# A change to a kernel

A Trainium2 kernel in Tile for eight cores. Each change is traced through the code before it is run; then its result is given, and at the end why.

## The inputs

From the reference program:

~~~python
kernel_name = 'mk_adaln_d2_jaxref_r8_6ee58f'
~~~

The reference program's inputs, by name, type and shape, before any split over the cores:

~~~text
L0_attn_x_bld: bfloat16 [32, 256, 128]
L0_attn_Wq: bfloat16 [128, 16, 64]
L0_attn_Wkv_down: bfloat16 [128, 32]
L0_attn_Wk_up: bfloat16 [32, 16, 64]
L0_attn_Wv_up: bfloat16 [32, 16, 64]
L0_attn_Wout: bfloat16 [16, 64, 128]
L0_ffn_sg_w: bfloat16 [256, 128]
L0_ffn_su_w: bfloat16 [256, 128]
L0_ffn_sd_w: bfloat16 [128, 256]
L0_ffn_router_w: bfloat16 [8, 128]
L0_ffn_routing_bias: bfloat16 [8]
L0_ffn_wg: bfloat16 [8, 256, 128]
L0_ffn_wu: bfloat16 [8, 256, 128]
L0_ffn_wd: bfloat16 [8, 128, 256]
L0_c: bfloat16 [32, 128]
L0_wmod: bfloat16 [128, 768]
L1_attn_W_z: bfloat16 [128, 128]
L1_attn_W_params: bfloat16 [96, 128]
L1_attn_conv_w: bfloat16 [128, 1, 4]
L1_attn_W_dt: bfloat16 [128, 64]
L1_attn_b_dt: bfloat16 [128]
L1_attn_A_log: bfloat16 [128, 16]
L1_attn_D: bfloat16 [128]
L1_attn_W_out: bfloat16 [128, 128]
L1_ffn_W_r: bfloat16 [128, 128]
L1_ffn_W_k: bfloat16 [128, 128]
L1_ffn_W_v: bfloat16 [128, 128]
L1_ffn_mu_r: bfloat16 [128]
L1_ffn_mu_k: bfloat16 [128]
L1_c: bfloat16 [32, 128]
L1_wmod: bfloat16 [128, 768]
~~~

## The kernel

This version passes the check below.

~~~python
import contextlib
import math
import concourse.bass as bass
import concourse.tile as tile
from concourse import mybir
F32, F16, BF16 = mybir.dt.float32, mybir.dt.float16, mybir.dt.bfloat16
AF = mybir.ActivationFunctionType
ALU = mybir.AluOpType
AX = mybir.AxisListType
NB = 4
T = 256
NT = NB * T
ALL = [list(range(8))]
LIMIT = 75.0
def input_shard_spec():
    b = ("core_a", "core_b", "hbm")
    return {
        "L0_attn_x_bld": (b, None, None),
        "L0_c": (b, None),
        "L1_c": (b, None),
    }
def kernel(tc, ins, outs):
    nc = tc.nc
    ins = {k: v[:] for k, v in ins.items()}
    out = outs[0][:]
    V, S, G, PE, SP = nc.vector, nc.scalar, nc.gpsimd, nc.tensor, nc.sync
    with tc.tile_pool(name="const", bufs=1) as cp, \
         tc.tile_pool(name="work", bufs=2) as wp, \
         tc.tile_pool(name="ps1", bufs=2, space=bass.MemoryType.PSUM) as p1, \
         tc.tile_pool(name="ps2", bufs=2, space=bass.MemoryType.PSUM) as p2, \
         tc.tile_pool(name="psa", bufs=2, space=bass.MemoryType.PSUM) as pa, \
         tc.tile_pool(name="dram", bufs=1, space=bass.MemoryType.DRAM) as dp:
        p1state = {"n": 0, "only": None}
        def ps1(dt=F32):
            p1state["n"] += 1
            tag = p1state["only"] or "AB" + str(p1state["n"] % 2)
            return p1.tile([128, 512 if dt == F32 else 1024], dt, name="ps1", tag=tag, bufs=1)
        def psden():
            return p1.tile([128, 512], F32, name="psden", tag="AB1", bufs=1)
        def ps2(dt=F32):
            return p2.tile([128, 2, 512 if dt == F32 else 1024], dt, name="ps2", tag="ps2")
        def psa(dt=F32):
            return pa.tile([128, 512], dt, name="psa", tag="psa")
        def ct(shape, dt, name):
            return cp.tile(shape, dt, name=name)
        cT = ct([128, 8], BF16, "cT")
        xb = ct([128, 8, 128], BF16, "xb")
        xsrc = ins["L0_attn_x_bld"].rearrange("b (p t) d -> p b (t d)", t=2)
        xv = xb[:].rearrange("p (b t) d -> p b (t d)", t=2)
        with nc.allow_non_contiguous_dma(reason="tiny"):
            S.dma_start(out=cT[:, 0:4], in_=ins["L0_c"].rearrange("b d -> d b"))
            S.dma_start(out=cT[:, 4:8], in_=ins["L1_c"].rearrange("b d -> d b"))
        S.dma_start(out=xv[:, 0:2], in_=xsrc[:, 0:2])
        tc.keep_in_program_order(S.preload_act_table_set("natural_log_exp_and_others"))
        wkvd = ct([128, 32], BF16, "wkvd")
        wmod = [ct([128, 768], BF16, "wmod0"), ct([128, 768], BF16, "wmod1")]
        G.dma_start(out=wmod[0][:], in_=ins["L0_wmod"])
        G.dma_start(out=wmod[1][:], in_=ins["L1_wmod"])
        wout = ct([128, 8, 128], BF16, "wout")
        G.dma_start(out=wout[:], in_=ins["L0_attn_Wout"].rearrange("(g two) k o -> (two k) g o", two=2))
        def tr(name, src, shape):
            t = ct(shape, BF16, name)
            SP.dma_start_transpose(out=t[:], in_=src)
            return t
        wkT = tr("wkT", ins["L0_attn_Wk_up"].rearrange("c h k -> c (h k)"), [128, 8, 32])
        wqT = tr("wqT", ins["L0_attn_Wq"].rearrange("d h k -> d (h k)"), [128, 8, 128])
        SP.dma_start(out=wkvd[:], in_=ins["L0_attn_Wkv_down"])
        SP.dma_start(out=xv[:, 2:4], in_=xsrc[:, 2:4])
        wvT = tr("wvT", ins["L0_attn_Wv_up"].rearrange("c h k -> c (h k)"), [128, 8, 32])
        rwT = ct([128, 8], BF16, "rwT")
        rbias = ct([128, 8], BF16, "rbias")
        cw = ct([128, 4], BF16, "cw")
        wdt = ct([128, 64], BF16, "wdt")
        vecs = ct([128, 4], BF16, "vecs")
        alog = ct([128, 16], BF16, "alog")
        sgT = tr("sgT", ins["L0_ffn_sg_w"], [128, 256])
        suT = tr("suT", ins["L0_ffn_su_w"], [128, 256])
        sdT = tr("sdT", ins["L0_ffn_sd_w"], [128, 2, 128])
        with nc.allow_non_contiguous_dma(reason="tiny"):
            SP.dma_start(out=rwT[:], in_=ins["L0_ffn_router_w"].rearrange("e d -> d e"))
            SP.dma_start(out=rbias[:], in_=ins["L0_ffn_routing_bias"].partition_broadcast(128))
        wgT = tr("wgT", ins["L0_ffn_wg"].rearrange("e i h -> (e i) h"), [128, 2048])
        wuT = tr("wuT", ins["L0_ffn_wu"].rearrange("e i h -> (e i) h"), [128, 2048])
        wdT = tr("wdT", ins["L0_ffn_wd"].rearrange("e h i -> (e h) i"), [128, 2, 1024])
        with nc.allow_non_contiguous_dma(reason="tiny"):
            SP.dma_start(out=cw[:], in_=ins["L1_attn_conv_w"].rearrange("e o k -> e (o k)"))
            SP.dma_start(out=wdt[:], in_=ins["L1_attn_W_dt"])
            SP.dma_start(out=alog[:], in_=ins["L1_attn_A_log"])
            for i, k in enumerate(("L1_attn_b_dt", "L1_attn_D", "L1_ffn_mu_r", "L1_ffn_mu_k")):
                SP.dma_start(out=vecs[:, i:i + 1], in_=ins[k].rearrange("(d o) -> d o", o=1))
        wzT = tr("wzT", ins["L1_attn_W_z"], [128, 128])
        wpT = tr("wpT", ins["L1_attn_W_params"], [128, 96])
        woT = tr("woT", ins["L1_attn_W_out"], [128, 128])
        wrT = tr("wrT", ins["L1_ffn_W_r"], [128, 128])
        wkkT = tr("wkkT", ins["L1_ffn_W_k"], [128, 128])
        wvvT = tr("wvvT", ins["L1_ffn_W_v"], [128, 128])
        idf = ct([128, 128], F32, "idf")
        V.memset(idf[:], 0.0)
        G.affine_select(out=idf[:], in_=idf[:], compare_op=ALU.not_equal, fill=1.0, base=0,
                        pattern=[[-1, 128]], channel_multiplier=1)
        idh = ct([128, 128], F16, "idh")
        V.memset(idh[:], 0.0)
        G.affine_select(out=idh[:], in_=idh[:], compare_op=ALU.not_equal, fill=1.0, base=0,
                        pattern=[[-1, 128]], channel_multiplier=1)
        oh = ct([128, 4, 32], BF16, "oh")
        V.memset(oh[:], 0.0)
        V.memset(oh[:, 0, 8:32], 1.0)
        for g in range(4):
            V.memset(oh[:, g, g:g + 5:4], 1.0)
        sel = ct([128, 4, 4, 32], BF16, "sel")
        G.memset(sel[:], 0.0)
        for o in (0, -4):
            G.affine_select(out=sel[:], in_=sel[:], compare_op=ALU.not_equal, fill=1.0, base=o,
                            pattern=[[-1, 4], [-32, 4], [0, 32]], channel_multiplier=1)
        nlo = ct([128, 1], F32, "nlo")
        nlo16 = ct([128, 4, 4], F32, "nlo16")
        G.memset(nlo16[:], 0.0)
        G.affine_select(out=nlo16[:], in_=nlo16[:], compare_op=ALU.not_equal, fill=1.0, base=0,
                        pattern=[[-1, 4], [-32, 4]], channel_multiplier=1)
        V.reduce_sum(out=nlo[:], in_=nlo16[:].rearrange("p a b -> p (a b)"), axis=AX.X)
        V.tensor_scalar_add(out=nlo[:], in0=nlo[:], scalar1=-1.0)
        ebase = ct([128, 8], F32, "ebase")
        V.memset(ebase[:], math.e)
        mhalf = ct([128, 4], F32, "mhalf")
        V.memset(mhalf[:], -0.5)
        cf = ct([128, 8], F32, "cf")
        V.tensor_copy(out=cf[:], in_=cT[:])
        th = ct([128, 8], F32, "th")
        S.activation(out=th[:], in_=cf[:], func=AF.Exp, scale=-1.0)
        sc = ct([128, 8], F32, "sc")
        V.tensor_scalar_add(out=th[:], in0=th[:], scalar1=1.0)
        V.reciprocal(out=th[:], in_=th[:])
        V.tensor_tensor(out=sc[:], in0=cf[:], in1=th[:], op=ALU.mult)
        sc3 = ct([128, 2, 3, 4], BF16, "sc3")
        scv = sc[:].rearrange("p (l b) -> p l b", l=2)
        for k in range(3):
            V.tensor_copy(out=sc3[:, :, k, :], in_=scv)
            if k < 2:
                V.tensor_tensor(out=scv, in0=scv, in1=sc3[:, :, k, :], op=ALU.subtract)
        mod = ct([128, 2, 6, 4], F32, "mod")
        pm = ps1()
        for l in range(2):
            for j in range(6):
                o = (l * 6 + j) * 12
                PE.matmul(pm[:, o:o + 12], lhsT=wmod[l][:, j * 128:(j + 1) * 128],
                          rhs=sc3[:, l].rearrange("p k b -> p (k b)"), start=True, stop=True)
        V.reduce_sum(out=mod[:].rearrange("p l j b -> p (l j) b"), in_=pm[:, 0:144].rearrange("p (lj k b) -> p lj b k", k=3, b=4), axis=AX.X)
        modv = mod[:].rearrange("p l (h j) b -> p j (l h) b", j=3)
        V.tensor_scalar_add(out=modv[:, 1], in0=modv[:, 1], scalar1=1.0)
        gate = ct([128, 4, 4, 128], F32, "gate")
        def gates():
            sg = ct([128, 4, 4], F32, "sg")
            V.tensor_scalar(out=sg[:], in0=modv[:, 2], scalar1=0.0, scalar2=2.0, op0=ALU.is_ge, op1=ALU.mult)
            V.tensor_scalar_add(out=sg[:], in0=sg[:], scalar1=-1.0)
            V.tensor_tensor(out=modv[:, 2], in0=modv[:, 2], in1=sg[:], op=ALU.mult)
            V.tensor_scalar_max(out=modv[:, 2], in0=modv[:, 2], scalar1=0.25)
            V.tensor_tensor(out=modv[:, 2], in0=modv[:, 2], in1=sg[:], op=ALU.mult)
            gm = ct([128, 4, 4], F32, "gm")
            gscr = dp.tile([4, 4, 128], F32, name="gscr")
            V.tensor_copy(out=gm[:], in_=modv[:, 2])
            V.tensor_scalar_mul(out=gm[:, 3], in0=gm[:, 3], scalar1=0.5)
            with nc.allow_non_contiguous_dma(reason="tiny"):
                SP.dma_start(out=gscr[:].rearrange("g b d -> d (g b)"), in_=gm[:].rearrange("p g b -> p (g b)"))
            for gi in range(4):
                SP.dma_start(out=gate[:, gi], in_=gscr[gi].partition_broadcast(128))
        wqk = ct([128, 4, 128], F16, "wqk")
        pq = ps2()
        for s_ in range(16):
            g, r = s_ // 4, s_ % 4
            o, j = 64 * (g // 2), (g % 2) * 4 + r
            PE.matmul(pq[:, g // 2, (s_ % 8) * 32:(s_ % 8) * 32 + 32], lhsT=wqT[o:o + 64, j, :], rhs=wkT[o:o + 64, j, :],
                      start=True, stop=True)
        S.mul(out=wqk[:].rearrange("p (a g) m -> p a (g m)", a=2), in_=pq[:, :, 0:256], mul=0.125)
        wkv4 = ct([128, 4, 32], BF16, "wkv4")
        G.tensor_copy(out=wkv4[:], in_=wkvd[:].unsqueeze(1).broadcast_to([128, 4, 32]))
        w2 = ct([128, 4, 128], F16, "w2")
        def make_w2():
            pw = ps2()
            for s_ in range(16):
                g, r = s_ // 4, s_ % 4
                o, j = 64 * (g // 2), (g % 2) * 4 + r
                PE.matmul(pw[32 * r:32 * r + 32, g // 2, (g % 2) * 128:(g % 2) * 128 + 128], lhsT=wvT[o:o + 64, j, :], rhs=wout[o:o + 64, j, :],
                          start=True, stop=True)
            S.copy(out=w2[:].rearrange("p (a g) m -> p a (g m)", a=2), in_=pw[:, :, 0:256])
        x = ct([128, 8, 128], F32, "x")
        epst = ct([128, 1], F32, "epst")
        V.memset(epst[:], 1e-5)
        def ln(gr, src, dt=F16, act=False, ps=ps1):
            mv = wp.tile([128, 4, 2], F32, name="mv", tag="mv")
            for t in range(4):
                st = wp.tile([128, 6], F32, name="st", tag="st", bufs=4)
                V.bn_stats(out=st[:], in_=src[:, 4 * gr + t, :])
                V.bn_aggr(out=mv[:, t, :], in_=st[:])
            rs = wp.tile([128, 4], F32, name="rs", tag="rs")
            if act:
                S.activation(out=rs[:], in_=mv[:, :, 1], func=AF.Ln, bias=epst[:, 0:1])
                S.activation(out=rs[:], in_=rs[:], func=AF.Exp, scale=-0.5)
            else:
                G.tensor_scalar(out=rs[:], in0=mv[:, :, 1], scalar1=1e-5, scalar2=None, op0=ALU.add)
                G.tensor_tensor(out=rs[:], in0=rs[:], in1=mhalf[:], op=ALU.pow)
            xn = wp.tile([128, 4, 128], dt, name="xn", tag="xn" + str(dt), bufs=1 if dt == F32 else 2)
            for t in range(4):
                V.tensor_scalar(out=xn[:, t, :], in0=src[:, 4 * gr + t, :], scalar1=mv[:, t, 0:1],
                                scalar2=rs[:, t:t + 1], op0=ALU.subtract, op1=ALU.mult)
            def trans():
                pt = ps(dt)
                for t in range(4):
                    PE.transpose(out=pt[:, t * 128:(t + 1) * 128], in_=xn[:, t, :],
                                 identity=(idf if dt == F32 else idh)[:])
                return pt[:, 0:512]
            return trans
        def nat(ap):
            return ap.rearrange("d (p t) -> d t p", t=2)
        def tp(ap):
            return ap.rearrange("d (t p) -> d t p", t=2)
        def resid(gr, gi, ps, src):
            tmp = wp.tile([128, 2, 2, 128], F32, name="tmp", tag="tmp", bufs=1)
            xs = x[:, 4 * gr:4 * gr + 4, :].rearrange("p (b t) d -> p b t d", t=2)
            V.tensor_tensor(out=tmp[:], in0=ps.rearrange("p (b t d) -> p b t d", b=2, t=2),
                            in1=gate[:, gi, 2 * gr:2 * gr + 2].unsqueeze(2).broadcast_to([128, 2, 2, 128]), op=ALU.mult)
            V.tensor_tensor(out=x[:, 4 * gr:4 * gr + 4, :], in0=src[:, 4 * gr:4 * gr + 4, :],
                            in1=tmp[:].rearrange("p b t d -> p (b t) d"), op=ALU.add)
        h1 = ct([128, NT], F16, "h1")
        qz = ct([128, 2, 8, 2, 256], BF16, "qz")
        qzv = qz[:].rearrange("p g r b d -> p (g r b d)").bitcast(F16).rearrange("p (k g c) -> p k g c", k=2, g=4)
        qT, zT = qzv[:, 0], qzv[:, 1]
        latT = ct([128, NT], F16, "latT")
        lat = ct([128, 8, 32], F16, "lat")
        def q_of(gr, g):
            c0 = gr * 512
            pq = ps2()[:, 0, :] if gr == 0 and g % 2 else ps1()[:]
            PE.matmul(pq, lhsT=wqk[:, g, :], rhs=h1[:, c0:c0 + 512], start=True, stop=True)
            if gr == 0 and g == 0:
                S.copy(out=qT[:, g, c0:c0 + 512], in_=pq)
            else:
                V.tensor_copy(out=qT[:, g, c0:c0 + 512], in_=pq)
        def qk(gr):
            tr_ = ln(gr, xb, act=True)
            yield
            pt = tr_()
            yield
            for b in (2 * gr, 2 * gr + 1):
                c0 = b * T
                if gr or b == 1:
                    V.tensor_scalar(out=nat(h1[:, c0:c0 + T]), in0=tp(pt[:, (b % 2) * T:(b % 2) * T + T]), scalar1=mod[:, 0, 1, b:b + 1],
                                    scalar2=mod[:, 0, 0, b:b + 1], op0=ALU.mult, op1=ALU.add)
                else:
                    S.activation(out=nat(h1[:, c0:c0 + T]), in_=tp(pt[:, (b % 2) * T:(b % 2) * T + T]), func=AF.Identity,
                                 scale=mod[:, 0, 1, b:b + 1], bias=mod[:, 0, 0, b:b + 1])
            yield
            c0 = gr * 512
            pl = ps1()
            PE.matmul(pl[:], lhsT=wkv4[:].rearrange("p a c -> p (a c)"), rhs=h1[:, c0:c0 + 512], start=True, stop=True)
            V.tensor_copy(out=latT[:, c0:c0 + 512], in_=pl[:])
            yield
            q_of(gr, 0)
            yield
            pl = ps1()
            for t in range(4):
                PE.matmul(pl[:, 32 * t:32 * t + 32], lhsT=h1[:, c0 + 128 * t:c0 + 128 * t + 128], rhs=wkvd[:],
                          start=True, stop=True)
            V.tensor_copy(out=lat[:, 4 * gr:4 * gr + 4, :].rearrange("p a c -> p (a c)"), in_=pl[:, 0:128])
            yield
            for g in range(1, 4):
                q_of(gr, g)
                yield
        marks = {}
        def attn_out(b):
            c0 = b * T
            po = ps1()
            for t in range(2):
                for g in range(4):
                    PE.matmul(po[:, t * 128:t * 128 + 128], lhsT=zT[:, g, c0 + t * 128:c0 + t * 128 + 128], rhs=w2[:, g, :],
                              start=(g == 0), stop=(g == 3))
                if t == 0:
                    yield
            tmp = wp.tile([128, 2, 128], F32, name="tmpa", tag="tmp", bufs=1)
            V.tensor_tensor(out=tmp[:], in0=po[:, 0:256].rearrange("p (t d) -> p t d", t=2),
                            in1=gate[:, 0, b:b + 1].broadcast_to([128, 2, 128]), op=ALU.mult)
            V.tensor_tensor(out=x[:, 2 * b:2 * b + 2, :], in0=xb[:, 2 * b:2 * b + 2, :], in1=tmp[:], op=ALU.add)
            yield
        live, zds, zus, dens = {}, {}, {}, {}
        def attn_s(h):
            i, hh = h // 2, h % 2
            b, g = i // 4, i % 4
            c0 = b * T
            ps = ps2()
            for k in range(2):
                for j in range(2):
                    r = 32 * (hh * 2 + j)
                    if k == 0:
                        PE.matmul(ps[:, j, 0:256], lhsT=latT[r:r + 32, c0:c0 + 128], rhs=qT[r:r + 32, g, c0:c0 + T], start=True, stop=True)
                    else:
                        PE.matmul(ps[:, j, 256:384], lhsT=latT[r:r + 32, c0 + 128:c0 + 256], rhs=qT[r:r + 32, g, c0 + 128:c0 + T], start=True, stop=True)
            return ps
        def attn_e(h, ps):
            pp = wp.tile([128, 2, 512], BF16, name="pp", tag="pp", bufs=6)
            marks["e"] = S.activation(out=pp[:, :, 0:384], in_=ps[:, :, 0:384], func=AF.Exp)
            dg = pp[:].rearrange("p j (k q) -> p j k q", q=256)[:, :, :, 0:128]
            marks["sel"] = G.affine_select(out=dg, in_=dg, compare_op=ALU.is_ge, fill=0.0, base=0,
                                           pattern=[[0, 2], [0, 2], [1, 128]], channel_multiplier=-1)
            live.setdefault(h // 2, []).append(pp)
        def attn_pv(i, k):
            b, g = i // 4, i % 4
            if k == 0:
                if g == 0:
                    dens[b] = psden()
                ps, o = dens[b], 0
            else:
                if g % 2 == 0:
                    zds[b] = psa()
                    PE.matmul(zds[b][:], lhsT=xb[:, 0, :], rhs=xb[:, 0:4, :], start=True, stop=True)
                ps, o = zds[b], (g % 2) * 256
            for t in range(2):
                for r in range(4):
                    lh = lat[:, 2 * b + t, :] if k else oh[:, g, :]
                    src = live[i][r // 2][:, r % 2, 0:256] if t == 0 else live[i][r // 2][:, r % 2, 256:384]
                    if k:
                        PE.matmul(ps[32 * r:32 * r + 32, o + t * 128:o + 256], lhsT=lh, rhs=src, start=(t == 0), stop=(t == 1))
                    else:
                        PE.matmul(ps[32 * r:32 * r + 32, t * 128:256], lhsT=lh, rhs=src, start=(g == 0 and t == 0), stop=(g == 3 and t == 1),
                                  skip_group_check=True)
            if k and g % 2:
                zu = wp.tile([128, 2, 256], F32, name="zu", tag="zu", bufs=3)
                marks["zu"] = V.tensor_copy(out=zu[:].rearrange("p a q -> p (a q)"), in_=ps[:])
                zus[b, g // 2] = zu
            if k:
                live.pop(i)
        def norm(b):
            c0 = b * T
            rd = wp.tile([128, 256], F32, name="rd", tag="rd", bufs=1)
            S.activation(out=rd[:], in_=dens[b][:, 0:256], func=AF.Ln)
            marks["rd"] = S.activation(out=rd[:], in_=rd[:], func=AF.Exp, scale=-1.0)
            rh = wp.tile([128, 2, 256], BF16, name="rh", tag="rh", bufs=1)
            V.tensor_copy(out=rh[:, 0], in_=rd[:])
            V.scalar_tensor_tensor(out=rh[:, 1], in0=rh[:, 0], scalar=nlo[:, 0:1], in1=rd[:], op0=ALU.mult, op1=ALU.add)
            yield
            yield
            yield
            for a in range(2):
                pr = ps1()
                for g in range(2):
                    PE.matmul(pr[:, g * 256:g * 256 + 256], lhsT=sel[:, 2 * a + g].rearrange("p r d -> p (r d)"), rhs=rh[:, 1], start=True, stop=True)
                v = lambda ap: ap.rearrange("p g (q t) -> p g t q", t=2)
                marks["z"] = V.tensor_tensor(out=zT[:, 2 * a:2 * a + 2, c0:c0 + T].rearrange("p g (t q) -> p g t q", t=2),
                                             in0=v(zus[b, a][:]), in1=v(pr[:].rearrange("p (g q) -> p g q", g=2)), op=ALU.mult)
                yield
        blk = ct([128, 4], F32, "blk")
        V.memset(blk[:], 1.0)
        G.affine_select(out=blk[:], in_=blk[:], compare_op=ALU.is_ge, fill=0.0, base=0, pattern=[[-32, 4]], channel_multiplier=1)
        G.affine_select(out=blk[:], in_=blk[:], compare_op=ALU.is_ge, fill=0.0, base=31, pattern=[[32, 4]], channel_multiplier=-1)
        aq = ct([128, 2, 4, 2], F32, "aq")
        l2m = ct([128, 8], F32, "l2m")
        flag = ct([1, 1], mybir.dt.int32, "flag")
        def bound(gr):
            c0 = gr * 512
            V.tensor_reduce(out=aq[:, gr], in_=qT[:, :, c0:c0 + 512].rearrange("p g (b t) -> p g b t", b=2), op=ALU.max, axis=AX.X,
                            apply_absolute_value=True)
            sq = wp.tile([128, 4, 32], F32, name="sq", tag="sq", bufs=1)
            lt = lat[:, 4 * gr:4 * gr + 4, :]
            V.tensor_tensor(out=sq[:], in0=lt, in1=lt, op=ALU.mult)
            V.reduce_sum(out=l2m[:, 4 * gr:4 * gr + 4], in_=sq[:], axis=AX.X)
        def bound_flag():
            aqf = aq[:].rearrange("p a g b -> p (a g b)")
            V.tensor_tensor(out=aqf, in0=aqf, in1=aqf, op=ALU.mult)
            lm = ct([128, 1], F32, "lm")
            V.reduce_max(out=lm[:], in_=l2m[:], axis=AX.X)
            pb = ps1()
            PE.matmul(pb[0:4, 0:16], lhsT=blk[:], rhs=aqf, start=True, stop=True)
            qm = ct([4, 1], F32, "qm")
            V.reduce_max(out=qm[:], in_=pb[0:4, 0:16], axis=AX.X)
            pb = ps1()
            PE.matmul(pb[0:1, 0:128], lhsT=lm[:], rhs=idf[:], start=True, stop=True)
            PE.matmul(pb[0:1, 128:132], lhsT=qm[:], rhs=idf[0:4, 0:4], start=True, stop=True)
            b2 = ct([1, 2], F32, "b2")
            V.reduce_max(out=b2[:, 0:1], in_=pb[0:1, 0:128], axis=AX.X)
            V.reduce_max(out=b2[:, 1:2], in_=pb[0:1, 128:132], axis=AX.X)
            V.tensor_tensor(out=b2[:, 0:1], in0=b2[:, 0:1], in1=b2[:, 1:2], op=ALU.mult)
            V.tensor_scalar(out=flag[:], in0=b2[:, 0:1], scalar1=LIMIT * LIMIT, scalar2=None, op0=ALU.is_le)
        def slow_attn(b, g):
            c0 = b * T
            z = psa()
            for t in range(2):
                n = 128 * (t + 1)
                sb = wp.tile([128, 4, 256], F32, name="sb", tag="sb", bufs=1)
                for a in range(2):
                    ps = ps2()
                    for j in range(2):
                        r = 32 * (2 * a + j)
                        PE.matmul(ps[:, j, 0:n], lhsT=qT[r:r + 32, g, c0 + 128 * t:c0 + 128 * t + 128], rhs=latT[r:r + 32, c0:c0 + n], start=True, stop=True)
                    V.tensor_copy(out=sb[:, 2 * a:2 * a + 2, 0:n], in_=ps[:, :, 0:n])
                dg = sb[:, :, 128 * t:128 * t + 128]
                G.affine_select(out=dg, in_=dg, compare_op=ALU.is_ge, fill=-3e38, base=0, pattern=[[0, 4], [-1, 128]], channel_multiplier=1)
                mx = wp.tile([128, 4], F32, name="mx", tag="mx", bufs=1)
                V.reduce_max(out=mx[:], in_=sb[:, :, 0:n], axis=AX.X)
                V.tensor_tensor(out=sb[:, :, 0:n], in0=sb[:, :, 0:n], in1=mx[:].unsqueeze(2).broadcast_to([128, 4, n]), op=ALU.subtract)
                S.activation(out=sb[:, :, 0:n], in_=sb[:, :, 0:n], func=AF.Exp)
                V.reduce_sum(out=mx[:], in_=sb[:, :, 0:n], axis=AX.X)
                V.reciprocal(out=mx[:], in_=mx[:])
                p16 = wp.tile([128, 4, 256], F16, name="p16", tag="sl")
                V.tensor_tensor(out=p16[:, :, 0:n], in0=sb[:, :, 0:n], in1=mx[:].unsqueeze(2).broadcast_to([128, 4, n]), op=ALU.mult)
                for k in range(t + 1):
                    pt = ps1(F16)
                    for r in range(4):
                        PE.transpose(out=pt[:, r * 128:r * 128 + 128], in_=p16[:, r, k * 128:k * 128 + 128], identity=idh[:])
                    pT = wp.tile([128, 512], F16, name="pT", tag="xe", bufs=3)
                    V.tensor_copy(out=pT[:], in_=pt[:, 0:512])
                    for r in range(4):
                        PE.matmul(z[32 * r:32 * r + 32, 128 * t:128 * t + 128], lhsT=lat[:, 2 * b + k, :], rhs=pT[:, r * 128:r * 128 + 128],
                                  start=(k == 0), stop=(k == t))
            V.tensor_copy(out=tp(zT[:, g, c0:c0 + T]), in_=nat(z[:, 0:256]))
        h2 = ct([128, NT], F16, "h2")
        wscr = dp.tile([2, 8, 512], F16, name="wscr")
        cscr = dp.tile([2, 16, 512], F16, name="cscr")
        cB = ct([128, 2, 16, 512], F16, "cB")
        rw32 = ct([128, 8], F32, "rw32")
        rb32 = ct([128, 8], F32, "rb32")
        NE = 9
        def router(gr):
            c0 = gr * 512
            tr_ = ln(gr, x, F32, act=(gr == 0))
            yield
            yield
            pt = tr_()
            yield
            h32 = wp.tile([128, 512], F32, name="h32", tag="h32", bufs=1)
            for b in (2 * gr, 2 * gr + 1):
                o = (b % 2) * T
                V.tensor_scalar(out=h32[:, o:o + T], in0=pt[:, o:o + T], scalar1=mod[:, 0, 4, b:b + 1], scalar2=mod[:, 0, 3, b:b + 1],
                                op0=ALU.mult, op1=ALU.add)
            V.tensor_copy(out=h2[:, c0:c0 + 512], in_=h32[:])
            yield
            pl = ps1()
            for t in range(4):
                PE.matmul(pl[:, t * 8:t * 8 + 8], lhsT=h32[:, t * 128:(t + 1) * 128], rhs=rw32[:], start=True, stop=True)
            yield
            lg = wp.tile([128, 4, 8], F32, name="lg", tag="lg")
            V.tensor_tensor(out=lg[:], in0=pl[:, 0:32].rearrange("p (t e) -> p t e", t=4),
                            in1=rb32[:].unsqueeze(1).broadcast_to([128, 4, 8]), op=ALU.add)
            m12 = wp.tile([128, 2, 4], F32, name="m12", tag="m12")
            V.reduce_max(out=m12[:, 0], in_=lg[:], axis=AX.X)
            ge1 = wp.tile([128, 4, 8], F32, name="ge1", tag="ge1")
            l2 = wp.tile([128, 4, 8], F32, name="l2", tag="l2")
            fl = lambda a: a[:].rearrange("p a b -> p (a b)")
            bc = lambda v: v.unsqueeze(2).broadcast_to([128, 4, 8])
            V.tensor_tensor(out=ge1[:], in0=lg[:], in1=bc(m12[:, 0]), op=ALU.is_ge)
            V.scalar_tensor_tensor(out=fl(l2), in0=fl(ge1), scalar=-1e30, in1=fl(lg), op0=ALU.mult, op1=ALU.add)
            V.reduce_max(out=m12[:, 1], in_=l2[:], axis=AX.X)
            V.tensor_tensor(out=l2[:], in0=l2[:], in1=bc(m12[:, 1]), op=ALU.is_ge)
            m12f = m12[:].rearrange("p a b -> p (a b)")
            V.tensor_scalar_mul(out=m12f, in0=m12f, scalar1=-1.0)
            if gr == 0:
                S.activation(out=m12f, in_=m12f, func=AF.Exp)
            else:
                G.tensor_tensor(out=m12f, in0=ebase[:], in1=m12f, op=ALU.pow)
            V.tensor_scalar_add(out=m12f, in0=m12f, scalar1=1.0)
            V.reciprocal(out=m12f, in_=m12f)
            sm = wp.tile([128, 4], F32, name="sm", tag="sm")
            V.tensor_tensor(out=sm[:], in0=m12[:, 0], in1=m12[:, 1], op=ALU.add)
            V.reciprocal(out=sm[:], in_=sm[:])
            V.tensor_tensor(out=m12[:], in0=m12[:], in1=sm[:].unsqueeze(1).broadcast_to([128, 2, 4]), op=ALU.mult)
            V.tensor_tensor(out=ge1[:], in0=ge1[:], in1=bc(m12[:, 0]), op=ALU.mult)
            V.tensor_tensor(out=l2[:], in0=l2[:], in1=bc(m12[:, 1]), op=ALU.mult)
            wt = wp.tile([128, 8, 4], F16, name="wt", tag="wt")
            V.tensor_tensor(out=wt[:].rearrange("p e t -> p t e"), in0=ge1[:], in1=l2[:], op=ALU.add)
            yield
            yield
            yield
            yield
            pw_ = ps1(F16)
            PE.transpose(out=pw_[0:32, 0:128], in_=wt[:].rearrange("p e t -> p (e t)"), identity=idh[:])
            wr = wp.tile([32, 128], F16, name="wr", tag="wr")
            V.tensor_copy(out=wr[:], in_=pw_[0:32, 0:128])
            SP.dma_start(out=wscr[gr].rearrange("e (t p) -> (e t) p", t=4), in_=wr[:])
            for q in range(4):
                SP.dma_start(out=cB[:, gr, 2 * q:2 * q + 2, :], in_=wscr[gr, 2 * q:2 * q + 2, :].partition_broadcast(128))
            yield
        def experts(gr):
            acc = psa()
            c0 = gr * 512
            hx = h2[:, c0:c0 + 512]
            W, sls, hes = {}, {}, {}
            def gate_up(e):
                if e == 0:
                    W[e] = sgT[:], suT[:], sdT[:], hx
                else:
                    o = (e - 1) * 256
                    xet = wp.tile([128, 512], F16, name="xe", tag="xe", bufs=3)
                    G.tensor_tensor(out=xet[:], in0=cB[:, gr, e - 1, :], in1=hx, op=ALU.mult)
                    W[e] = wgT[:, o:o + 256], wuT[:, o:o + 256], wdT[:, :, (e - 1) * 128:e * 128], xet[:]
                pg = ps2()
                sls[e] = wp.tile([128, 2, 512], F16, name="sl", tag="sl")
                for j in range(2):
                    PE.matmul(pg[:, j, :], lhsT=W[e][0][:, j * 128:(j + 1) * 128], rhs=hx, start=True, stop=True)
                marks["silu"] = S.activation(out=sls[e][:], in_=pg[:], func=AF.Silu)
            def up(e):
                hes[e] = wp.tile([128, 2, 512], F16, name="he", tag="he", bufs=3)
                for j in range(2):
                    pu = ps1()
                    marks["pe"] = PE.matmul(pu[:], lhsT=W[e][1][:, j * 128:(j + 1) * 128], rhs=W[e][3], start=True, stop=True)
                    marks["dve"] = V.tensor_tensor(out=hes[e][:, j, :], in0=pu[:], in1=sls[e][:, j, :], op=ALU.mult)
            def down(e):
                for t in range(4):
                    for j in range(2):
                        PE.matmul(acc[:, t * 128:(t + 1) * 128], lhsT=hes[e][:, j, t * 128:(t + 1) * 128], rhs=W[e][2][:, j, :],
                                  start=(e == 0 and t == 0 and j == 0), stop=(e == NE - 1 and j == 1), skip_group_check=True)
            gate_up(0)
            for e in range(NE):
                if e + 1 < NE:
                    gate_up(e + 1)
                up(e)
                if e:
                    down(e - 1)
                yield
            down(NE - 1)
            resid(gr, 1, acc[:], x)
        h3 = ct([128, NB, T + 3], F16, "h3")
        dcw = ct([128, 4, 128], F16, "dcw")
        wdtT = ct([64, 128], BF16, "wdtT")
        vf = ct([128, 4], F32, "vf")
        A = ct([128, 16], F32, "A")
        dgA = ct([128, 16, 128], BF16, "dgA")
        dgM = ct([128, 16, 128], BF16, "dgM")
        wrA = ct([128, 2, 128], F16, "wrA")
        wkA = ct([128, 2, 128], F16, "wkA")
        h4 = ct([128, NB, T + 1], F16, "h4")
        def ssm_consts():
            V.memset(h3[:, :, 0:3], 0.0)
            V.memset(h4[:, :, 0:1], 0.0)
            idb = ct([128, 128], BF16, "idb")
            V.tensor_copy(out=idb[:], in_=idh[:])
            yield
            pt = ps1(BF16)
            PE.transpose(out=pt[0:64, 0:128], in_=wdt[:], identity=idb[:])
            V.tensor_copy(out=wdtT[:], in_=pt[0:64, 0:128])
            yield
            V.tensor_copy(out=vf[:], in_=vecs[:])
            S.activation(out=A[:], in_=alog[:], func=AF.Exp)
            V.tensor_scalar_mul(out=A[:], in0=A[:], scalar1=-1.0)
            mk = ct([128, 16], F32, "mk")
            V.tensor_scalar(out=mk[:], in0=A[:], scalar1=-1e-5, scalar2=None, op0=ALU.is_gt)
            rA = ct([128, 16], F32, "rA")
            V.tensor_scalar_add(out=rA[:], in0=A[:], scalar1=1e-10)
            V.scalar_tensor_tensor(out=rA[:], in0=mk[:], scalar=-1.0, in1=rA[:], op0=ALU.mult, op1=ALU.add)
            V.reciprocal(out=rA[:], in_=rA[:])
            nm = ct([128, 16], F32, "nm")
            V.tensor_scalar(out=nm[:], in0=mk[:], scalar1=-1.0, scalar2=1.0, op0=ALU.mult, op1=ALU.add)
            V.tensor_tensor(out=rA[:], in0=rA[:], in1=nm[:], op=ALU.mult)
            omu = ct([128, 2], F32, "omu")
            V.tensor_scalar(out=omu[:], in0=vf[:, 2:4], scalar1=-1.0, scalar2=1.0, op0=ALU.mult, op1=ALU.add)
            bi = lambda n: idb[:].unsqueeze(1).broadcast_to([128, n, 128])
            bs = lambda v, n: v.unsqueeze(2).broadcast_to([128, n, 128])
            G.tensor_tensor(out=dcw[:], in0=bi(4), in1=bs(cw[:], 4), op=ALU.mult)
            yield
            for q in range(4):
                o = slice(4 * q, 4 * q + 4)
                G.tensor_tensor(out=dgA[:, o], in0=bi(4), in1=bs(rA[:, o], 4), op=ALU.mult)
                G.tensor_tensor(out=dgM[:, o], in0=bi(4), in1=bs(mk[:, o], 4), op=ALU.mult)
                yield
            for i, (wa, w) in enumerate(((wrA, wrT), (wkA, wkkT))):
                G.tensor_scalar(out=wa[:, 0, :], in0=w[:], scalar1=vf[:, 2 + i:3 + i], scalar2=0.0, op0=ALU.mult, op1=ALU.add)
                G.tensor_scalar(out=wa[:, 1, :], in0=w[:], scalar1=omu[:, i:i + 1], scalar2=0.0, op0=ALU.mult, op1=ALU.add)
        sz = ct([128, NT], F16, "sz")
        u = ct([128, NT], F16, "u")
        uS = ct([128, NB, T], F16, "uS")
        dtS = ct([128, NB, T], F32, "dtS")
        dtu = ct([128, NB, T], BF16, "dtu")
        ut = ct([64, NT], F16, "ut")
        cTs = ct([16, NT], F16, "cTs")
        def fl2(ap):
            return ap.rearrange("p b t -> p (b t)")
        def ssm_pre(gr, ps):
            c0 = gr * 512
            B = slice(2 * gr, 2 * gr + 2)
            tr_ = ln(gr, x, ps=ps)
            yield
            pt = tr_()
            for b in (2 * gr, 2 * gr + 1):
                o = (b % 2) * T
                S.activation(out=nat(h3[:, b, 3:]), in_=tp(pt[:, o:o + T]), func=AF.Identity, scale=mod[:, 1, 1, b:b + 1], bias=mod[:, 1, 0, b:b + 1])
            yield
            pc = ps()
            for k in range(4):
                PE.matmul(pc[:], lhsT=dcw[:, k, :], rhs=h3[:, B, k:k + T], start=(k == 0), stop=(k == 3))
            S.activation(out=u[:, c0:c0 + 512], in_=pc[:], func=AF.Silu)
            pp_ = ps()
            PE.matmul(pp_[0:64, :], lhsT=wpT[:, 0:64], rhs=h3[:, B, 3:], start=True, stop=True)
            V.tensor_copy(out=ut[:, c0:c0 + 512], in_=pp_[0:64, :])
            yield
            pz = ps()
            PE.matmul(pz[:], lhsT=wzT[:], rhs=h3[:, B, 3:], start=True, stop=True)
            S.activation(out=sz[:, c0:c0 + 512], in_=pz[:], func=AF.Silu)
            pd = ps()
            PE.matmul(pd[:], lhsT=wdtT[:], rhs=ut[:, c0:c0 + 512], start=True, stop=True)
            pdr = pd[:].rearrange("p (b t) -> p b t", b=2)
            S.activation(out=dtS[:, B, 1:], in_=pdr[:, :, 0:T - 1], func=AF.Softplus, bias=vf[:, 0:1])
            S.activation(out=dtS[:, B, 0:1], in_=pdr[:, :, 0:1], func=AF.Softplus, bias=vf[:, 0:1])
            u2 = u[:, c0:c0 + 512].rearrange("p (b t) -> p b t", b=2)
            V.tensor_copy(out=uS[:, B, 1:], in_=u2[:, :, 0:T - 1])
            V.tensor_copy(out=uS[:, B, 0:1], in_=u2[:, :, 0:1])
            G.tensor_tensor(out=dtu[:, B], in0=dtS[:, B], in1=uS[:, B], op=ALU.mult)
            yield
            pcT = ps()
            PE.matmul(pcT[0:16, :], lhsT=wpT[:, 80:96], rhs=h3[:, B, 3:], start=True, stop=True)
            V.tensor_copy(out=cTs[:, c0:c0 + 512], in_=pcT[0:16, :])
            SP.dma_start(out=cscr[gr], in_=cTs[:, c0:c0 + 512])
            for q in range(4):
                SP.dma_start(out=cB[:, gr, q * 4:q * 4 + 4, :], in_=cscr[gr, q * 4:q * 4 + 4, :].partition_broadcast(128))
            yield
        yg = ct([128, NT], F16, "yg")
        def ssm(gr):
            c0 = gr * 512
            B = slice(2 * gr, 2 * gr + 2)
            y = psa()
            live2 = {}
            pfs = {}
            def front(n):
                a = wp.tile([128, 2, T], F32, name="a", tag="a", bufs=4)
                S.activation(out=a[:], in_=dtS[:, B], func=AF.Exp, scale=A[:, n:n + 1])
                ee = wp.tile([128, 2, T], F16, name="ee", tag="ee", bufs=3)
                marks["act"] = S.activation(out=ee[:], in_=a[:], func=AF.Copy, bias=-1.0)
                fa = wp.tile([128, 2, T], F16, name="fa", tag="fa", bufs=3)
                marks["pool"] = G.tensor_tensor(out=fa[:], in0=ee[:], in1=uS[:, B], op=ALU.mult)
                if n % 2 == 0:
                    pfs[n // 2] = ps2()
                pf = pfs[n // 2][:, n % 2, :]
                PE.matmul(pf, lhsT=dgA[:, n, :], rhs=fl2(fa[:]), start=True, stop=False)
                marks["pe"] = PE.matmul(pf, lhsT=dgM[:, n, :], rhs=fl2(dtu[:, B]), start=False, stop=True)
                live2[n] = a, pf
            def back(n):
                a, pf = live2.pop(n)
                hs = wp.tile([128, 2, T], F16, name="hs", tag="hs", bufs=3)
                for b in range(2):
                    V.tensor_tensor_scan(out=hs[:, b, :], data0=a[:, b, :], data1=pf[:, b * T:b * T + T],
                                         initial=0.0, op0=ALU.mult, op1=ALU.add)
                hc = wp.tile([128, 2, T], F16, name="hc", tag="hc", bufs=3)
                marks["dve"] = V.tensor_tensor(out=fl2(hc[:]), in0=fl2(hs[:]), in1=cB[:, gr, n, :], op=ALU.mult)
                PE.matmul(y[:], lhsT=idh[:], rhs=fl2(hc[:]), start=(n == 0), stop=(n == 15))
            front(0)
            front(1)
            for n in range(16):
                if n + 2 < 16:
                    front(n + 2)
                back(n)
                yield
            ysb = wp.tile([128, 512], F32, name="ysb", tag="ysb", bufs=1)
            V.scalar_tensor_tensor(out=ysb[:], in0=u[:, c0:c0 + 512], scalar=vf[:, 1:2], in1=y[:], op0=ALU.mult, op1=ALU.add)
            for b in range(2):
                V.tensor_tensor(out=tp(yg[:, c0 + b * T:c0 + b * T + T]), in0=nat(ysb[:, b * T:b * T + T]),
                                in1=nat(sz[:, c0 + b * T:c0 + b * T + T]), op=ALU.mult)
        mine = ct([128, 2, 2, 256], BF16, "mine")
        every = qz
        def tail(gr):
            c0 = gr * 512
            B = slice(2 * gr, 2 * gr + 2)
            po = ps1()
            for t in range(4):
                PE.matmul(po[:, t * 128:(t + 1) * 128], lhsT=yg[:, c0 + t * 128:c0 + t * 128 + 128], rhs=woT[:], start=True, stop=True)
            resid(gr, 2, po[:], x)
            yield
            tr_ = ln(gr, x)
            yield
            pt = tr_()
            for b in (2 * gr, 2 * gr + 1):
                o = (b % 2) * T
                S.activation(out=nat(h4[:, b, 1:]), in_=tp(pt[:, o:o + T]), func=AF.Identity, scale=mod[:, 1, 4, b:b + 1], bias=mod[:, 1, 3, b:b + 1])
            yield
            pk, pr_ = ps1(), ps1()
            for i in range(2):
                PE.matmul(pk[:], lhsT=wkA[:, i, :], rhs=h4[:, B, 1 - i:T + 1 - i], start=(i == 0), stop=(i == 1))
            for b in range(2):
                for t in range(2):
                    for i in range(2):
                        PE.matmul(pr_[:, b * T + t * 128:b * T + t * 128 + 128], lhsT=h4[:, 2 * gr + b, 1 - i + t:T + 1 - i:2], rhs=wrA[:, i, :],
                                  start=(i == 0), stop=(i == 1))
            ka = wp.tile([128, 512], F16, name="ka", tag="ka", bufs=1)
            S.activation(out=ka[:], in_=pk[:], func=AF.Relu)
            k2 = wp.tile([128, 512], F16, name="k2", tag="k2", bufs=1)
            for b in range(2):
                o = b * T
                V.tensor_tensor(out=tp(k2[:, o:o + T]), in0=nat(ka[:, o:o + T]), in1=nat(ka[:, o:o + T]), op=ALU.mult)
            tr_ = wp.tile([128, 512], F32, name="tr_", tag="tr_", bufs=1)
            S.activation(out=tr_[:], in_=pr_[:], func=AF.Tanh, scale=0.5)
            rg = wp.tile([128, 2, 2, 128], F32, name="rg", tag="rg", bufs=1)
            v4 = lambda ap: ap.rearrange("p (b t d) -> p b t d", b=2, t=2)
            for b in range(2):
                V.scalar_tensor_tensor(out=rg[:, b], in0=v4(tr_[:])[:, b], scalar=1.0,
                                       in1=gate[:, 3, 2 * gr + b].unsqueeze(1).broadcast_to([128, 2, 128]), op0=ALU.add, op1=ALU.mult)
            yield
            pv = ps1()
            for t in range(4):
                PE.matmul(pv[:, t * 128:(t + 1) * 128], lhsT=k2[:, t * 128:(t + 1) * 128], rhs=wvvT[:], start=True, stop=True)
            V.tensor_tensor(out=rg[:], in0=rg[:], in1=v4(pv[:]), op=ALU.mult)
            V.tensor_tensor(out=mine[:, gr].rearrange("p b (t d) -> p (b t) d", t=2), in0=rg[:].rearrange("p b t d -> p (b t) d"),
                            in1=x[:, 4 * gr:4 * gr + 4, :], op=ALU.add)
            send(gr)
            yield
        def send(gr):
            with tc.collective(replica_groups=ALL, shared_outs=[every[:, gr]], sems=1) as cc:
                (recv,) = cc.sems
                inc = cc.remote_dma_broadcast_einops(every[:, gr], mine[:, gr], remote_sem=recv, repeat="R p b d -> S p R b d")
                cc.wait_inc(recv, inc, acquire=[every[:, gr]])
            for b in range(2):
                SP.dma_start(out=out.rearrange("(r b) (p t) d -> b p r (t d)", b=NB, t=2)[2 * gr + b], in_=every[:, gr, :, b, :])
        def weave(main, filler=None, at=()):
            for i, _ in enumerate(main):
                if filler is not None and i in at:
                    next(filler, None)
            if filler is not None:
                for _ in filler:
                    pass
        def drain(g):
            for _ in g:
                pass
        ET = mybir.EngineType
        drain(qk(0))
        p1state["only"] = "AB0"
        gates()
        make_w2()
        warm = psa()
        for _ in range(18):
            PE.matmul(warm[:], lhsT=xb[:, 0, :], rhs=xb[:, 0:4, :], start=True, stop=True)
        fill = {h: [] for h in range(40)}
        def place(gen, hs):
            for h in hs:
                fill[h].append(gen)
        def bflag():
            with tc.issue_after(marks["zu"].ins):
                bound(0)
                V.tensor_copy(out=rw32[:], in_=rwT[:])
                V.tensor_copy(out=rb32[:], in_=rbias[:])
            yield
            with tc.issue_after(marks["zu"].ins):
                bound(1)
            yield
            with tc.issue_after(marks["zu"].ins):
                bound_flag()
            yield
        norms = [norm(b) for b in range(NB)]
        outs_ = [attn_out(b) for b in range(NB)]
        rt0 = router(0)
        place(qk(1), range(1, 12))
        for b in range(3):
            place(norms[b], range(8 * b + 10, 8 * b + 15))
            place(outs_[b], range(8 * b + 15, 8 * b + 18))
        place(bflag(), [14, 17, 20])
        place(rt0, range(26, 34))
        with tc.manual_schedule(engines={ET.PE}):
            pss = {0: attn_s(0), 1: attn_s(1)}
            for h in range(34):
                if h < 32:
                    attn_e(h, pss.pop(h))
                if h >= 2:
                    attn_pv(h // 2 - 1, h % 2)
                for gen in fill[h]:
                    next(gen, None)
                if h + 2 < 32:
                    pss[h + 2] = attn_s(h + 2)
            next(norms[3])
            drain(rt0)
            drain(norms[3])
        fr = nc.values_load(flag[0:1, 0:1], min_val=0, max_val=1)
        with tc.If(fr == 0):
            for b in range(NB):
                for g in range(4):
                    slow_attn(b, g)
            for b in range(3):
                drain(attn_out(b))
            drain(router(0))
        p1state["only"] = None
        drain(outs_[3])
        with tc.issue_after(marks["sel"].ins):
            for gr in range(2):
                G.memset(every[:, gr, 0, 0, 0:1], 0.0)
        def after(gen, ms):
            while True:
                with contextlib.ExitStack() as es:
                    for m in ms:
                        es.enter_context(tc.issue_after(m.ins))
                    if next(gen, 0) == 0:
                        return
                yield
        sc_ = after(ssm_consts(), [marks[k] for k in ("sel", "e", "z")])
        rt1 = router(1)
        ex0 = experts(0)
        for i in range(12):
            next(rt1, None)
            if i % 2:
                next(ex0, None)
        drain(rt1)
        weave(ex0, sc_, at=(0, 1, 2, 3, 4, 5, 6, 7, 8))
        weave(experts(1), ssm_pre(0, psa), at=(1, 2, 3, 4, 5))
        weave(ssm(0), ssm_pre(1, ps1), at=(1, 2, 3, 4, 5))
        weave(ssm(1), tail(0), at=(2, 4, 6, 8, 10))
        for _ in tail(1):
            pass
~~~

## The check

Each version is built for the chip and then run in the instruction-level simulator with its race detector on. The run must end, and the outputs must be finite and agree with the reference within bounds. A version can fail by a data race, a semaphore race, a deadlock, NaN or inf, wrong values, a read of memory that it has not written, or a refusal by the build. The simulator fills memory that was never written with NaN and refuses most reads of bytes that still belong to an earlier tile. Tile gives a tile its slot at its first write; tiles of one tag take their slots in the order in which the code first writes them, while other ready work may be reordered; a deadlock over slots is found when the kernel is built. The race detector takes semaphore waits and drains, with what follows from them, as order. Queue order serves between TensorE's matmuls and transposes, except in the row-tile case below; on another engine it does not order a compute instruction's write after an earlier compute instruction's read, whatever the distance. It also counts as data races, when nothing orders them, two engines on one PSUM bank and 32-partition quadrant, reads included; two matmuls from different row tiles of one tiling mode into one bank and quadrant; and two Pool instructions in which different Q7 cores both read or both write the same 16 partitions, the cores being counted from each operand's start partition. A wait on an engine's compute instruction covers its earlier compute instructions. Most reads of SBUF or PSUM bytes last written under another tensor's name are refused, padding included.

## Change 1, to the kernel above

~~~diff
--- before.py
+++ after.py
@@ -309,7 +309,8 @@
             else:
                 if g % 2 == 0:
                     zds[b] = psa()
-                    PE.matmul(zds[b][:], lhsT=xb[:, 0, :], rhs=xb[:, 0:4, :], start=True, stop=True)
+                    for _ in range(3 if i < 4 else 1):
+                        PE.matmul(zds[b][:], lhsT=xb[:, 0, :], rhs=xb[:, 0:4, :], start=True, stop=True)
                 ps, o = zds[b], (g % 2) * 256
             for t in range(2):
                 for r in range(4):
@@ -354,21 +355,26 @@
         flag = ct([1, 1], mybir.dt.int32, "flag")
         def bound(gr):
             c0 = gr * 512
-            V.tensor_reduce(out=aq[:, gr], in_=qT[:, :, c0:c0 + 512].rearrange("p g (b t) -> p g b t", b=2), op=ALU.max, axis=AX.X,
-                            apply_absolute_value=True)
+            for g in range(4):
+                V.tensor_reduce(out=aq[:, gr, g], in_=qT[:, g, c0:c0 + 512].rearrange("p (b t) -> p b t", b=2), op=ALU.max, axis=AX.X,
+                                apply_absolute_value=True)
+                yield
             sq = wp.tile([128, 4, 32], F32, name="sq", tag="sq", bufs=1)
             lt = lat[:, 4 * gr:4 * gr + 4, :]
             V.tensor_tensor(out=sq[:], in0=lt, in1=lt, op=ALU.mult)
             V.reduce_sum(out=l2m[:, 4 * gr:4 * gr + 4], in_=sq[:], axis=AX.X)
+            yield
         def bound_flag():
             aqf = aq[:].rearrange("p a g b -> p (a g b)")
             V.tensor_tensor(out=aqf, in0=aqf, in1=aqf, op=ALU.mult)
             lm = ct([128, 1], F32, "lm")
             V.reduce_max(out=lm[:], in_=l2m[:], axis=AX.X)
+            yield
             pb = ps1()
             PE.matmul(pb[0:4, 0:16], lhsT=blk[:], rhs=aqf, start=True, stop=True)
             qm = ct([4, 1], F32, "qm")
             V.reduce_max(out=qm[:], in_=pb[0:4, 0:16], axis=AX.X)
+            yield
             pb = ps1()
             PE.matmul(pb[0:1, 0:128], lhsT=lm[:], rhs=idf[:], start=True, stop=True)
             PE.matmul(pb[0:1, 128:132], lhsT=qm[:], rhs=idf[0:4, 0:4], start=True, stop=True)
@@ -486,7 +492,7 @@
                 else:
                     o = (e - 1) * 256
                     xet = wp.tile([128, 512], F16, name="xe", tag="xe", bufs=3)
-                    G.tensor_tensor(out=xet[:], in0=cB[:, gr, e - 1, :], in1=hx, op=ALU.mult)
+                    marks["xe"] = G.tensor_tensor(out=xet[:], in0=cB[:, gr, e - 1, :], in1=hx, op=ALU.mult)
                     W[e] = wgT[:, o:o + 256], wuT[:, o:o + 256], wdT[:, :, (e - 1) * 128:e * 128], xet[:]
                 pg = ps2()
                 sls[e] = wp.tile([128, 2, 512], F16, name="sl", tag="sl")
@@ -718,24 +724,29 @@
         gates()
         make_w2()
         warm = psa()
-        for _ in range(18):
+        for _ in range(22):
             PE.matmul(warm[:], lhsT=xb[:, 0, :], rhs=xb[:, 0:4, :], start=True, stop=True)
+        for _ in range(4):
+            PE.matmul(warm[:], lhsT=h1[:, 0:128], rhs=h1[:, 0:512], start=True, stop=True)
         fill = {h: [] for h in range(40)}
         def place(gen, hs):
             for h in hs:
                 fill[h].append(gen)
         def bflag():
-            with tc.issue_after(marks["zu"].ins):
-                bound(0)
-                V.tensor_copy(out=rw32[:], in_=rwT[:])
-                V.tensor_copy(out=rb32[:], in_=rbias[:])
-            yield
-            with tc.issue_after(marks["zu"].ins):
-                bound(1)
-            yield
-            with tc.issue_after(marks["zu"].ins):
-                bound_flag()
-            yield
+            V.tensor_copy(out=rw32[:], in_=rwT[:])
+            V.tensor_copy(out=rb32[:], in_=rbias[:])
+            yield from bound(0)
+            yield from bound(1)
+            yield from bound_flag()
+            yield
+        def after(gen, ms):
+            while True:
+                with contextlib.ExitStack() as es:
+                    for m in ms:
+                        es.enter_context(tc.issue_after(marks[m].ins))
+                    if next(gen, 0) == 0:
+                        return
+                yield
         norms = [norm(b) for b in range(NB)]
         outs_ = [attn_out(b) for b in range(NB)]
         rt0 = router(0)
@@ -743,7 +754,7 @@
         for b in range(3):
             place(norms[b], range(8 * b + 10, 8 * b + 15))
             place(outs_[b], range(8 * b + 15, 8 * b + 18))
-        place(bflag(), [14, 17, 20])
+        place(after(bflag(), ["zu"]), range(12, 27))
         place(rt0, range(26, 34))
         with tc.manual_schedule(engines={ET.PE}):
             pss = {0: attn_s(0), 1: attn_s(1)}
@@ -772,20 +783,12 @@
         with tc.issue_after(marks["sel"].ins):
             for gr in range(2):
                 G.memset(every[:, gr, 0, 0, 0:1], 0.0)
-        def after(gen, ms):
-            while True:
-                with contextlib.ExitStack() as es:
-                    for m in ms:
-                        es.enter_context(tc.issue_after(m.ins))
-                    if next(gen, 0) == 0:
-                        return
-                yield
-        sc_ = after(ssm_consts(), [marks[k] for k in ("sel", "e", "z")])
+        sc_ = after(ssm_consts(), ["xe", "silu", "dve"])
         rt1 = router(1)
         ex0 = experts(0)
         for i in range(12):
             next(rt1, None)
-            if i % 2:
+            if i % 3 == 2:
                 next(ex0, None)
         drain(rt1)
         weave(ex0, sc_, at=(0, 1, 2, 3, 4, 5, 6, 7, 8))
~~~

### Trace

1. Hunks, in order.
 - `attn_pv`: the filler matmul into `zds[b][:]` (tag "psa") runs 3 times for i < 4, otherwise once.
 - `bound`: one `[128,4,2]` reduce becomes four `[128,2]` reduces into `aq[:, gr, g]`. There is a yield after each and another after the `l2m` reduce.
 - `bound_flag`: becomes a generator, with a yield after `lm` and another after `qm`. Its two `pb = ps1()` tiles now fall in different segments.
 - `gate_up`: stores `marks["xe"]`.
 - Warm-up: 22 matmuls from `xb`, then 4 from `h1`, into `warm`.
 - `bflag`: rewritten with `yield from`.
 - `after`: moved up, and now takes mark names.
 - Placement of `bflag`: `[14, 17, 20]` becomes `range(12, 27)`, wrapped in `after(..., ["zu"])`.
 - `sc_`: waits on "xe", "silu", "dve". `ex0` advances on `i % 3 == 2`.

2. Filler in `attn_pv`. At i=0 and i=2 (g even, b=0) three matmuls write the same 512 fp32 columns, one bank, each with `start=True`. Does the repeat disturb the later groups? The real groups open with `start=(t == 0)` per quadrant 32*r, which clears the bits again and overwrites. The operand `xb[:, 0:4, :]` is the half loaded by `xv[:, 0:2]`. All of this is TensorE with K=128, hence one row tile and queue order. Nothing is lost.

3. Warm-up with `h1`. `drain(qk(0))` has written `h1[:, 0:512]` for both batches through `nat(...)` before these lines. The stationary operand is [128,128] F16, the moving one [128,512] F16, and the output is one bank. `warm` has no reader, so its values do not matter. Legal.

4. `bound` shapes. `qT[:, g, c0:c0 + 512]` viewed as "p b t" is [128,2,256], and reducing X gives [128,2]. `aq[:, gr, g]` is [128,2]. Over gr=0,1 and g=0..3 all 16 columns are written before `aqf` is squared. The shapes agree.

5. Does `marks["zu"]` exist at h=12? `attn_pv(h // 2 - 1, h % 2)` with k=1 and g=1 first occurs at i=1, that is h=5. It does. In `after`, `next(gen, 0)` gives None on a yield, and `None == 0` is False, so the wrapper yields; on exhaustion it returns. `bound(1)` reads `qT` columns 512..1023. `qk(1)` has nine yields starting at h=1, so its last `q_of` is traced at h=9, ahead of any `bound(1)` segment.

6. Segments of `bflag`, one per h from 12.
 - `bound(0)`: h=12 (copies and g=0), 13, 14, 15, then the `sq` part at 16.
 - `bound(1)`: h=17, 18, 19, 20, then `sq` at 21.
 - `bound_flag`: `aqf` and `lm` at h=22; the first `pb` and `qm` at h=23; the second `pb` and the flag at h=24.
 That makes 13 yields in 15 places, so `flag` is written before `values_load`.

7. Which other generators hold a `ps1` tile at h=23 and h=24? `p1state["only"] = "AB0"` is set before the loop, so every `ps1()` there takes tag "AB0" with `bufs=1`: one slot. For b=1, `place(outs_[b], range(8 * b + 15, 8 * b + 18))` is h=23, 24, 25. It is placed before `bflag`, so `fill[23]` is [outs_[1], bflag].

8. `attn_out(1)` at h=23: `po = ps1()`, then four matmuls for t=0 into `po[:, 0:128]`, then `if t == 0: yield`. `po` now owns the AB0 slot. Its t=1 matmuls, and the `V.tensor_tensor` that reads `po[:, 0:256]`, are traced only at h=24.

9. In the same fill pass at h=23, `bflag` runs `pb = ps1()` and `PE.matmul(pb[0:4, 0:16], lhsT=blk[:], ...)`. This is the first write of a new AB0 tile. It needs the single slot, which is released only after all accessors of `po`: the t=1 matmuls and the VectorE multiply.

10. Can the t=1 matmuls go ahead of the `pb` matmul? The loop sits in `with tc.manual_schedule(engines={ET.PE}):`. By its name and argument this takes the written order for TensorE. The written order is: po t=0 matmuls (h=23), pb matmul (h=23), `attn_s(25)` matmuls, the h=24 matmuls, then po t=1 matmuls (h=24). The pb matmul waits for the release of `po`; that release waits for matmuls behind it on the same engine. This is a cycle. The Trainium skill ("TensorE: Matmul & The Clock Gate") states that only LDWEIGHTS is pulled ahead while MATMULs stay in program order, so the chip would not break it either.

11. Did the former placement avoid this? `bound_flag` ran whole at h=20. `norm(1)` occupies h=18..22 but reaches `pr = ps1()` only on its fourth and fifth calls, h=21 and 22, while `attn_out(0)` holds `po` over h=15 and 16 only. No AB0 tile was open at h=20, so the slot was free in turn. The new spread moves the first `pb` by three half-steps, into the open span of `po`.

12. Could `pb` land in another slot? "AB1" is used only by `psden`; "AB" + parity is taken only when `only` is None, which is set again after the loop. The tag is AB0 on every path here. The second `pb` at h=24 runs after `outs_[1]` has closed `po`, so it would be harmless alone.

13. Remaining places. "xe" is first set in `gate_up(1)` on the first `next(ex0)` (i=2), before `sc_` is advanced in `weave`; "silu" and "dve" are set there too. `ex0` gets four nexts (i=2, 5, 8, 11) of its nine yields, and `weave` takes the rest, after which `sc_` is drained. These edges point backwards to already traced instructions, so, slot waits aside, they add no cycle.

14. Weighing. The filler, the shapes and the marks close. The AB0 overlap at h=23 does not depend on timing: the one slot is held by a half-filled `po` whose completion stands behind the matmul that wants the slot. The one assumption is that `manual_schedule` keeps TensorE in written order. The forecast is a slot deadlock, found when the kernel is built.

Verdict before the run: it deadlocks (chance of passing: 5 in 100).

### Result

The version deadlocked.

~~~text
concourse.bass_interp.DeadlockException: Deadlock detected!
Tile ps1_926 (needed by I-927, InstMatmult from kernel.py::374) is waiting for a slot of tag 'AB0' of pool 'ps1' (bufs=1); all of that tag's slots are held by ps1_921.
If the tiles on a line above must be live at the same time, raise bufs= for their tag or give some of them another tag.
Core 0, ins I-929, InstTensorReduce from kernel.py::376 deadlocked waiting for instruction I-927, InstMatmult from kernel.py::374 to complete in instruction I-929
Core 0, ins I-931, InstMatmult from kernel.py::292 deadlocked waiting for instruction I-927, InstMatmult from kernel.py::374 to start in instruction I-931
Core 0, ins I-932, InstMatmult from kernel.py::292 deadlocked waiting for instruction I-931, InstMatmult from kernel.py::292 to start in instruction I-932
Core 0, ins I-933, InstMatmult from kernel.py::294 deadlocked waiting for instruction I-931, InstMatmult from kernel.py::292 to start in instruction I-933
Core 0, ins I-933, InstMatmult from kernel.py::294 deadlocked waiting for instruction I-932, InstMatmult from kernel.py::292 to start in instruction I-933
Core 0, ins I-934, InstMatmult from kernel.py::294 deadlocked waiting for instruction I-933, InstMatmult from kernel.py::294 to start in instruction I-934
Core 0, ins I-938, InstMatmult from kernel.py::322 deadlocked waiting for instruction I-934, InstMatmult from kernel.py::294 to start in instruction I-938
Core 0, ins I-939, InstMatmult from kernel.py::322 deadlocked waiting for instruction I-938, InstMatmult from kernels/ti
~~~

## Trying a fix

Steps 7 to 10 found this fault. `ps1_921` is `po` of `attn_out(1)`; `ps1_926`, needed by I-927 at line 374, is the first `pb`. The queued matmuls at line 294 are the t=1 half. `range(12, 27)` must give `pb` a half-step with `po` closed.

~~~diff
--- before.py
+++ after.py
@@ -755,5 +755,5 @@
             place(norms[b], range(8 * b + 10, 8 * b + 15))
             place(outs_[b], range(8 * b + 15, 8 * b + 18))
-        place(after(bflag(), ["zu"]), range(12, 27))
+        place(after(bflag(), ["zu"]), range(13, 28))
         place(rt0, range(26, 34))
         with tc.manual_schedule(engines={ET.PE}):
~~~

The first `pb` moves to h=24 and the second to h=25. In `fill[24]`, `outs_[1]` stands first and closes `po`, so its matmuls precede `pb`. `rt0` and `norms[2]` start at 26 and open no AB0 tile before 28. Fifteen places still cover thirteen yields, and the "zu" mark of h=25 is traced before its segment. The remaining risk is at i=2, where `ex0` asks for slots while `rt1` holds `pt`; its readers are on VectorE, outside the manual order. Chance of passing: 85 in 100.

The patched version passed the check.

The pass confirms that no slot cycle remains and that the risk named at i=2 did not stop it; the patched version was not run on a chip. "The queued matmuls at line 294 are the t=1 half" is false: they are the k=1 matmuls of `attn_s(25)`. The patch cures the fault and keeps every hunk, giving up one half-step of `bflag`'s start. `range(10, 25)` would also fit by the code, untried.

## Why change 1 failed

The rule is that a slot stays held until its tile's last accessor, so under a fixed TensorE order no TensorE instruction may first write a new tile of a one-slot tag in front of an accessor of the open tile that is itself on TensorE, or that waits for a TensorE instruction written later. It comes from the code and the message. In the passing kernel `bound_flag` ran whole at h=20, with no `po` open.

On a chip. The build stops while the instructions are being ordered, so no program exists and nothing reaches a chip.

The trace in hindsight. The forecast was right, and by the real cause. Steps 7 to 10 decided it, and they hold.

Recounted: 13 yields of `bflag` over 15 places, norm(1) reaching `pr` at h=21 and 22, nine yields of `qk(1)` ending at h=9, four advances of `ex0`. All hold.

Step 10 read the meaning of `manual_schedule` from its name and argument; the chain of TensorE waits "to start" now supports it. The pass of the patched version agrees with steps 2 to 6 and 13, which found no fault in the filler, shapes and marks, though no run tested those hunks alone.

To carry over. When a generator that takes a tile from a one-slot tag is split or moved among others woven into a manually ordered engine, list for each step which tile of that tag is open across a yield. No first write of another tile of the tag on that engine may be written before an accessor of the open tile that is on the same engine or that waits for a later instruction of it. Accessors on other engines that need nothing later from it may be written afterwards: in the patched version `norms[2]` writes its first `pr` at h=29 before the VectorE reads of the `pt` that `rt0` opened at h=28, and that version passed.
